# A change to a kernel

A Trainium2 kernel in Tile for eight cores. Each change is traced through the code before it is run; then its result is given, and at the end why.

## The inputs

From the reference program:

~~~python
kernel_name = 'mk_rec_standalone_d1_rec_r8_a6d737'
~~~

The reference program's inputs, by name, type and shape, before any split over the cores:

~~~text
r_x: bfloat16 [1024, 50, 300]
r_label_embedding: bfloat16 [1024, 200, 300]
L0_rec_w1: bfloat16 [300, 8]
L0_rec_b1: bfloat16 [8]
L0_rec_w2: bfloat16 [8, 1]
L0_rec_w3: bfloat16 [300, 8]
L0_rec_b3: bfloat16 [8]
L0_rec_w4: bfloat16 [8, 1]
L0_rec_w5: bfloat16 [600, 300]
L0_rec_b5: bfloat16 [300]
L0_rec_w6: bfloat16 [300, 300]
L0_rec_b6: bfloat16 [300]
L0_rec_w7: bfloat16 [44850, 300]
L0_rec_b7: bfloat16 [300]
L0_rec_w8: bfloat16 [600, 300]
L0_rec_b8: bfloat16 [300]
L0_rec_v: bfloat16 [300, 4]
~~~

## The kernel

This version passes the check below.

~~~python
import numpy as np
import ml_dtypes
import concourse.bass as bass
from concourse import mybir
from concourse.masks import make_identity
dt = mybir.dt
BF = dt.bfloat16
F32 = dt.float32
OP = mybir.AluOpType
AF = mybir.ActivationFunctionType
AX = mybir.AxisListType
S8 = ("core_a", "core_b", "hbm")
GROUPS = [list(range(8))]
E = 300
T, R = 6, 8
PAD = -4294967295.0
SPLIT = [(4, 12)] * 7 + [(5, 5)]
PIECES = ((0, 4), (4, 7), (7, 8))
def input_shard_spec():
    return {"r_x": (S8, None, None), "r_label_embedding": (S8, None, None)}
def _tables():
    blocks = []
    for jb in range(38):
        lo, hi = 1 + R * jb, min(R * jb + R, 299)
        j0 = min(lo, 292)
        for ib in range(50):
            i0 = T * ib
            if i0 >= hi:
                continue
            blocks.append((i0, j0, lo, hi))
    assert len(blocks) <= 1024
    idx = np.zeros((8, 128, 4 + T), np.int32)
    msk = np.zeros((8, 128, T, R), np.float32)
    for n in range(1024):
        c, p = n % 8, n // 8
        i0, j0, lo, hi = blocks[n] if n < len(blocks) else (0, 1, 1, 0)
        idx[c, p, 0], idx[c, p, 1], idx[c, p, 8], idx[c, p, 9] = i0, j0, E + i0, E + j0
        for a in range(T):
            i = i0 + a
            idx[c, p, 2 + a] = i * (599 - i) // 2 + j0 - i - 1
            for t in range(R):
                j = j0 + t
                if lo <= j <= hi and i < j:
                    msk[c, p, a, t] = 1.0
    assert idx.min() >= 0 and idx[:, :, 2:8].max() + R <= 44850
    return idx, msk
def kernel(tc, ins, outs):
    nc = tc.nc
    x, lab, w7 = ins["r_x"], ins["r_label_embedding"], ins["L0_rec_w7"]
    W = {k: ins["L0_rec_" + k] for k in ("w1", "b1", "w2", "w3", "b3", "w4", "w5", "b5", "w6", "b6", "b7", "w8", "b8", "v")}
    idx_np, msk_np = _tables()
    idx_d = nc.inline_tensor(idx_np, name="pair_idx")
    msk_d = nc.inline_tensor(msk_np, name="pair_msk")
    cst = np.zeros((128, 128 + 128), np.float32)
    for p in range(128):
        cst[p, (p % 16) * 8:(p % 16) * 8 + 8] = 1.0
        cst[p, 128 + (p % 8) * 16 + p // 8] = 1.0
    cst_d = nc.inline_tensor(cst.astype(ml_dtypes.bfloat16), name="sel_cst")
    bm_np = np.zeros((100, 2), np.float32)
    bm_np[:50, 0] = 1.0
    bm_np[50:, 1] = 1.0
    bm_d = nc.inline_tensor(bm_np, name="half_msk")
    hdr = [nc.dram_tensor(f"h_all{q}", [2, E, 256], BF) for q in range(2)]
    with (
        tc.sbuf_pool(name="const", bufs=1) as cp,
        tc.sbuf_pool(name="work", bufs=2) as wk,
        tc.psum_pool(name="ps", bufs=1) as pp,
    ):
        mine = [cp.tile([16, hi - lo, 200], BF, name=f"mine{lo}") for lo, hi in PIECES]
        every = [nc.dram_tensor(f"res_all{lo}", [8, hi - lo, 16, 200], BF) for lo, hi in PIECES]
        frs = [cp.tile([128, E], BF, name=f"fr{s}") for s in range(8)]
        with (
            tc.collective(
                replica_groups=GROUPS,
                shared_outs=[h[:, :, :] for h in hdr] + [f[:] for f in frs] + [e[:, :, :, :] for e in every],
                sems=10 + len(PIECES),
            ) as cc,
        ):
            _body(tc, nc, cc, cp, wk, pp, x, lab, w7, W, idx_d, msk_d, cst_d, bm_d, hdr, mine, every, frs, outs)
def _body(tc, nc, cc, cp, wk, pp, x, lab, w7, W, idx_d, msk_d, cst_d, bm_d, hdr, mine, every, frs, outs):
    V, A, G, P, SP = nc.vector, nc.scalar, nc.gpsimd, nc.tensor, nc.sync
    big = lambda nm: wk.tile([128, 25, E], BF, name=nm, tag="big", bufs=4)
    def psum(shape, dtype, nm, tag="mm", bufs=3):
        return pp.tile(shape, dtype, name=nm, tag=tag, bufs=bufs)
    xq = []
    def load_x(q, parts):
        xt = big(f"xt{q}")[0:100, 0:16, :]
        for lo, hi in parts:
            d = SP.dma_start(out=xt[:, lo:hi, :], in_=x[32 * q + 2 * lo:32 * q + 2 * hi].rearrange("(g t) n e -> (t n) g e", t=2))
        xq.append(xt)
        return d
    w13 = cp.tile([100, 2, 3, 8], BF, name="w13")
    w24 = cp.tile([8, 2], BF, name="w24")
    b13 = cp.tile([8, 2], BF, name="b13")
    it = cp.tile([128, 4 + T], dt.int32, name="it")
    with nc.allow_non_contiguous_dma(reason="small weights"):
        for h, (a, b) in enumerate((("w1", "w2"), ("w3", "w4"))):
            A.dma_start(out=w13[:, h], in_=W[a][:, :].rearrange("(c p) t -> p c t", p=100))
        A.dma_start(out=w24[:, 0:1], in_=W["w2"][:, :])
        load_x(0, ((0, 8), (8, 16)))
        SP.dma_start(out=w24[:, 1:2], in_=W["w4"][:, :])
        load_x(1, ((0, 16),))
        pid = G.partition_id()
        G.dma_start(out=it[:], in_=idx_d[bass.ds(pid, 1), :, :].rearrange("a p n -> (a p) n"))
        for h in range(2):
            G.dma_start(out=b13[:, h:h + 1], in_=W["b1" if h == 0 else "b3"][:].rearrange("(t o) -> t o", o=1))
    w5 = cp.tile([100, 6 * E + 28], BF, name="w5")
    SP.dma_start(out=w5[:, 0:6 * E].rearrange("p (c e) -> p c e", c=6), in_=W["w5"][:, :].rearrange("(c p) e -> p c e", p=100))
    load_x(2, ((0, 16),))
    load_x(3, ((0, 16),))
    bm = cp.tile([100, 2], F32, name="bm")
    SP.dma_start(out=bm[:], in_=bm_d[:, :])
    br = cp.tile([9, 100], BF, name="br")
    for k, b in enumerate(("b5", "b6", "b7")):
        SP.dma_start(out=br[3 * k:3 * k + 3, :], in_=W[b][:].rearrange("(c e) -> c e", c=3))
    mk = cp.tile([128, T, R], F32, name="mk")
    pid2 = SP.partition_id()
    SP.dma_start(out=mk[:], in_=msk_d[bass.ds(pid2, 1), :, :, :].rearrange("a p n m -> (a p) n m"))
    cs = cp.tile([128, 256], BF, name="cs")
    SP.dma_start(out=cs[:], in_=cst_d[:, :])
    b8 = cp.tile([1, E], BF, name="b8")
    SP.dma_start(out=b8[:], in_=W["b8"][:].rearrange("(o e) -> o e", o=1))
    w6 = cp.tile([100, 3, E], BF, name="w6")
    SP.dma_start(out=w6[:], in_=W["w6"][:, :].rearrange("(c p) e -> p c e", p=100))
    w8 = cp.tile([100, 6, E], BF, name="w8")
    SP.dma_start(out=w8[:], in_=W["w8"][:, :].rearrange("(c p) e -> p c e", p=100))
    sel = cs[:, 0:128]
    gat = cs[:, 128:256].rearrange("p (g b) -> p g b", g=8)
    lts = []
    st = {}
    def load_label(s_, gate):
        lt = big(f"lt{s_}")
        for lo, hi in ((0, 13), (13, 25)):
            d = SP.dma_start(out=lt[:, lo:hi, :], in_=lab[16 * s_:16 * (s_ + 1), :, :].rearrange("b (g k) u -> (b g) k u", g=8)[:, lo:hi, :])
            if lo == 0:
                tc.add_manual_dep(d.ins, gate.ins.name, mybir.DependencyInfo(mybir.DependencyClass.Sync, mybir.DependencyReason.DATA), reason="keep the DMA queues short for the exchanges")
        lts.append(lt)
    with tc.manual_schedule():
        warm = cp.tile([128, 512], BF, name="warm")
        V.memset(warm[:], 0.0)
        ones = cp.tile([1, 128], BF, name="ones")
        V.memset(ones[:], 1.0)
        ident = cp.tile([128, 128], BF, name="ident")
        make_identity(nc, ident[:])
        idf = cp.tile([100, 100], F32, name="idf")
        make_identity(nc, idf[:])
        V.memset(w5[:, 6 * E:], 0.0)
        xTs = [cp.tile([100, 828], BF, name=f"xT{k}") for k in range(6)]
        for xT in xTs:
            V.memset(xT[:, 800:], 0.0)
        tl = cp.tile([1, 8], F32, name="tl")
        A.activation(tl[:], ones[0:1, 0:8], AF.Exp)
        pw_ = psum([128, 512], F32, "pwarm", "acc", 2)
        def busy(n):
            for _ in range(n):
                P.matmul(pw_[:], lhsT=warm[:, 0:128], rhs=warm[:], start=True, stop=True)
        busy(9)
        pbds = [cp.tile([100, 4, 288], BF, name=f"pbd{q}") for q in range(2)]
        for q in range(2):
            G.memset(pbds[q][:], 0.0)
        vi = cp.tile([128, T * 4], BF, name="vi")
        vj = cp.tile([128, R * 4], BF, name="vj")
        off = lambda k: bass.IndirectOffsetOnAxis(ap=it[:, k:k + 1], axis=0)
        G.indirect_dma_start(out=vi[:], out_offset=None, in_=W["v"][:, :], in_offset=off(0))
        G.indirect_dma_start(out=vj[:], out_offset=None, in_=W["v"][:, :], in_offset=off(1))
        wt = [cp.tile([128, R, E], BF, name=f"wt{a}") for a in range(T)]
        def load_w7(a):
            st["w7", a] = G.indirect_dma_start(out=wt[a][:].rearrange("p r e -> p (r e)"), out_offset=None, in_=w7[:, :], in_offset=off(2 + a))
        for a in range(5):
            load_w7(a)
        gp = cp.tile([128, T, R, 4], F32, name="gp")
        vj4 = vj[:].rearrange("p (r c) -> p r c", c=4)
        for a in range(T):
            G.tensor_tensor(out=gp[:, a], in0=vj4, in1=vi[:, None, a * 4:(a + 1) * 4].to_broadcast([128, R, 4]), op=OP.mult)
        sela = cp.tile([128, 128, 8], BF, name="sela")
        G.tensor_copy(sela[:], ident[:, :, None].to_broadcast([128, 128, 8]))
        gg = cp.tile([128, T, R], F32, name="gg")
        def pair_g():
            V.tensor_reduce(out=gg[:], in_=gp[:], axis=AX.X, op=OP.add)
            V.tensor_tensor(out=gg[:], in0=gg[:], in1=mk[:], op=OP.mult)
        todo = {0: [], 1: [], 2: []}
        for a_ in range(T):
            for t_ in range(R):
                todo[2 if t_ == 6 else 1 if t_ == 4 else 0].append((a_, t_))
        def scale(eng, n):
            for _ in range(min(n, len(todo[eng]))):
                a, t = todo[eng].pop(0)
                o, sc = wt[a][:, t, :], gg[:, a, t:t + 1]
                if eng == 2:
                    G.tensor_scalar(o, o, sc, None, op0=OP.mult)
                elif eng == 1:
                    A.activation(o, o, AF.Copy, scale=sc)
                else:
                    V.tensor_scalar(o, o, sc, None, op0=OP.mult)
        wab = cp.tile([100, 3, 2, 2], BF, name="wab")
        bz = cp.tile([64, 1], F32, name="bz")
        bT = cp.tile([100, 9], F32, name="bT")
        def score_weights():
            pm = psum([128, 512], F32, "pm")
            wT = cp.tile([8, 2, E], BF, name="wT")
            for h in range(2):
                pw = psum([8, 3, 100], BF, "pw")
                for c in range(3):
                    P.transpose(pw[:, c, :], w13[:, h, c, :], ident[0:100, 0:100])
                V.tensor_copy(wT[:, h, :].rearrange("t (c e) -> t c e", c=3), pw[:])
            for h in range(2):
                for c in range(3):
                    P.matmul(pm[0:100, h * 3 + c:h * 3 + c + 1], lhsT=wT[:, h, c * 100:(c + 1) * 100], rhs=w24[:, h:h + 1], start=True, stop=True)
            pmv = pm[0:100, 0:6].rearrange("p (h c) -> p c h", c=3)
            V.tensor_copy(wab[:, :, :, 0], pmv)
            V.tensor_tensor(out=wab[:, :, :, 1], in0=pmv, in1=wab[:, :, :, 0], op=OP.subtract)
        def score_bias():
            b13x = cp.tile([8, 2, 2, 32], BF, name="b13x")
            V.memset(b13x[:], 0.0)
            for h in range(2):
                V.tensor_copy(b13x[:, h, h, :], b13[:, h:h + 1].to_broadcast([8, 32]))
            pm = psum([64, 1], F32, "pmb")
            for h in range(2):
                P.matmul(pm[:], lhsT=b13x[:, h].rearrange("t a b -> t (a b)"), rhs=w24[:, h:h + 1], start=(h == 0), stop=(h == 1))
            V.tensor_copy(bz[:], pm[:])
        def bias_T():
            pbt = psum([100, 9], BF, "pbt")
            P.transpose(pbt[:], br[:], ident[0:9, 0:9])
            V.tensor_copy(bT[:], pbt[:])
        def tr(u):
            q, hf = u // 2, u % 2
            for c in range(3):
                pt = psum([100, 8, 100], BF, "pt", "res", 1) if c == 2 else psum([100, 8, 100], BF, "pt", "tp", 2)
                if c == 2:
                    busy(1)
                for g in range(8):
                    P.transpose(pt[:, g, :], xq[q][:, 8 * hf + g, c * 100:(c + 1) * 100], ident[0:100, 0:100])
                xT = xTs[3 * hf + c][:, 0:800].rearrange("p (g m) -> p g m", g=8)
                if c == 1 and hf == 0:
                    V.tensor_copy(xT, pt[:])
                else:
                    A.copy(xT, pt[:])
        def score(u):
            if u % 4 == 0:
                st["sc", u // 4] = psum([128, 32, 2, 2], F32, "sc")
            sc = st["sc", u // 4]
            for g in range(8):
                for c in range(3):
                    P.matmul(sc[:, 8 * (u % 4) + g], lhsT=xTs[3 * (u % 2) + c][:, g * 100:g * 100 + 128], rhs=wab[:, c].rearrange("p h l -> p (h l)"), start=(c == 0), stop=(c == 2))
        def mask_ops(q):
            xu = xq[q].bitcast(dt.uint16)
            if q % 2 == 0:
                st["am", q // 2] = wk.tile([100, 32], F32, name="am")
                st["zz", q // 2] = wk.tile([100, 2, 2, 32], F32, name="zz")
            am, zz = st["am", q // 2], st["zz", q // 2]
            mm = wk.tile([100, 16, 284], dt.uint16, name="mm", tag="prod")
            flat = mm[:].rearrange("p g n -> p (g n)")
            m1, m2, m3, m4 = [flat[:, 16 * o:16 * (o + n)].rearrange("p (g n) -> p g n", g=16) for o, n in ((0, 150), (150, 76), (226, 38), (264, 20))]
            V.tensor_tensor(out=m1, in0=xu[:, :, 0:150], in1=xu[:, :, 150:300], op=OP.bitwise_or)
            yield
            V.tensor_tensor(out=m2, in0=m1[:, :, 0:76], in1=m1[:, :, 74:150], op=OP.bitwise_or)
            yield
            V.tensor_tensor(out=m3, in0=m2[:, :, 0:38], in1=m2[:, :, 38:76], op=OP.bitwise_or)
            yield
            V.tensor_tensor(out=m4, in0=m3[:, :, 0:20], in1=m3[:, :, 18:38], op=OP.bitwise_or)
            yield
            V.tensor_scalar(m4, m4, 0x7FFF, None, op0=OP.bitwise_and)
            yield
            V.tensor_reduce(out=am[:, 16 * (q % 2):16 * (q % 2) + 16], in_=m4, axis=AX.X, op=OP.max)
            yield
            if q % 2 == 1:
                V.tensor_scalar(zz[:, 1], am[:, None, :].to_broadcast([100, 2, 32]), 0.0, PAD, op0=OP.is_equal, op1=OP.mult)
            yield
        def step(gen, n=1):
            for _ in range(n):
                next(gen, None)
        def zsum(q):
            V.tensor_reduce(out=st["zz", q][:, 0].rearrange("p h g -> p g h"), in_=st["sc", q][0:100], axis=AX.X, op=OP.add)
        def z0(q):
            zz = st["zz", q]
            zt = psum([64, 2, 100], F32, "zt")
            for k in range(2):
                P.transpose(zt[:, k, :], zz[:, k].rearrange("p h g -> p (h g)"), idf[:])
            s = wk.tile([64, 100], F32, name="s")
            A.activation(s[:], zt[:, 0, :], AF.Exp, bias=bz[:])
            st["s", q] = s, zt
        def z1(q):
            s, zt = st["s", q]
            s2 = wk.tile([64, 2, 50], F32, name="s2")
            nm = wk.tile([64, 2], F32, name="nm")
            for t in range(2):
                V.tensor_tensor_reduce(out=s2[:, t], in0=zt[:, 1, 50 * t:50 * t + 50], in1=s[:, 50 * t:50 * t + 50], scale=-1.0, scalar=3.0e38, op0=OP.add, op1=OP.min, accum_out=nm[:, t:t + 1])
            pe = wk.tile([64, 2, 50], F32, name="pe")
            sm = wk.tile([64, 2], F32, name="sm")
            for t in range(2):
                A.activation(pe[:, t, :], s2[:, t], AF.Exp, scale=-1.0, bias=nm[:, t:t + 1], accum_out=sm[:, t:t + 1])
            st["pe", q] = pe, sm
        def z2(q):
            pe, sm = st["pe", q]
            rs = wk.tile([64, 2], F32, name="rs")
            V.reciprocal(rs[:], sm[:])
            pb = wk.tile([64, 2, 50], BF, name="pb")
            V.tensor_tensor(out=pb[:], in0=pe[:], in1=rs[:, :, None].to_broadcast([64, 2, 50]), op=OP.mult)
            st["pb", q] = pb
        def z3(q):
            pb = st["pb", q]
            ptr = psum([100, 2, 32], BF, "ptr")
            P.transpose(ptr[:].rearrange("p h g -> p (h g)"), pb[:].rearrange("p t n -> p (t n)"), ident[0:64, 0:64])
            pv = pbds[q][:].rearrange("p j (i x) -> p j i x", x=36)
            for t in range(2):
                V.tensor_scalar(pv[:, :, :, 2 * t:2 * t + 2], ptr[:].rearrange("p h (j i) -> p j i h", j=4), bm[:, t:t + 1], None, op0=OP.mult)
        def pool_q(q):
            pq = psum([128, E], F32, "pq", "acc", 2)
            for i in range(8):
                for j in range(4):
                    g = 8 * j + i
                    P.matmul(pq[32 * j:32 * j + 32, :], lhsT=pbds[q][:, j, 32 * i:32 * i + 32], rhs=xq[2 * q + g // 16][:, g % 16, :], start=(i == 0), stop=(i == 7), tile_position=(0, 32 * j), skip_group_check=True)
            qs = wk.tile([128, E], BF, name="qs")
            A.copy(qs[:], pq[:])
            st["qs", q] = qs
        def q_tr(q):
            qs = st["qs", q]
            pt = psum([100, 3, 128], BF, "qt")
            for c in range(3):
                P.transpose(pt[:, c, :], qs[:, c * 100:(c + 1) * 100], ident[:])
            qT = wk.tile([100, 2, 3, 64], BF, name="qT")
            pv = pt[:].rearrange("p c (b h) -> p h c b", h=2)
            V.tensor_copy(qT[:, 0], pv[:, 0])
            A.copy(qT[:, 1], pv[:, 1])
            st["qT", q] = qT
        hT = cp.tile([100, 3, 128], BF, name="hT")
        def dense_h(q):
            qT = st["qT", q]
            ph = psum([128, 3, 64], F32, "ph")
            for c in range(3):
                for k in range(6):
                    P.matmul(ph[:, c, :], lhsT=w5[:, k * E + c * 100:k * E + c * 100 + 128], rhs=qT[:, k // 3, k % 3, :], start=(k == 0), stop=(k == 5))
            hq = wk.tile([100, 2, 3, 32], BF, name="hq")
            V.tensor_tensor(out=hq[:].rearrange("p f c b -> p c f b"), in0=ph[0:100].rearrange("p c (f b) -> p c f b", f=2), in1=bT[:, 0:3, None, None].to_broadcast([100, 3, 2, 32]), op=OP.add)
            inc = cc.remote_dma_broadcast_einops(hdr[q][:, :, :].rearrange("f (c p) (r b) -> f c p r b", c=3, r=8), hq[:], remote_sem=cc.sems[q], repeat="R p f c b -> S f c p R b")
            cc.wait_inc(cc.sems[q], inc, acquire=[hdr[q][:, :, :]])
            A.copy(hT[:, :, 64 * q:64 * (q + 1)].rearrange("p c (f b) -> p f c b", f=2), hq[:])
        hab = {}
        def expand(k):
            src = hdr[k // 2][:, :, :].rearrange("f e n -> (f e) n")
            ha = cp.tile([128, T, 256], BF, name=f"ha{k}")
            hb = cp.tile([128, R, 256], BF, name=f"hb{k}")
            o = (8, 9) if k % 2 else (0, 1)
            st["ha", k] = G.indirect_dma_start(out=ha[:].rearrange("p t b -> p (t b)"), out_offset=None, in_=src, in_offset=off(o[0]))
            G.indirect_dma_start(out=hb[:].rearrange("p t b -> p (t b)"), out_offset=None, in_=src, in_offset=off(o[1]))
            hab[k] = ha, hb
        xas = {}
        def make_xa(s_, a):
            q, hf = s_ // 2, s_ % 2
            ha, hb = hab[q]
            xa = wk.tile([128, R, 128], BF, name="xa", bufs=8)
            bv = hb[:].rearrange("p t (r f b) -> p t r f b", r=8, f=2)[:, :, :, hf, :]
            av = ha[:].rearrange("p t (r f b) -> p t r f b", r=8, f=2)[:, :, :, hf, :]
            V.tensor_tensor(out=xa[:].rearrange("p t (r b) -> p t r b", r=8), in0=bv, in1=av[:, a:a + 1].to_broadcast([128, R, 8, 16]), op=OP.mult)
            xas[s_, a] = xa
        ms = [mask_ops(q) for q in range(4)]
        tr(0)
        tr(1)
        busy(1)
        score_weights()
        step(ms[0], 7)
        busy(2)
        score(0)
        busy(1)
        tr(2)
        step(ms[1], 2)
        score(1)
        busy(1)
        tr(3)
        step(ms[1], 5)
        score(2)
        busy(1)
        tr(4)
        step(ms[2], 1)
        score(3)
        zsum(0)
        busy(1)
        tr(5)
        score_bias()
        z0(0)
        step(ms[2], 1)
        z1(0)
        step(ms[2], 2)
        score(4)
        z2(0)
        busy(1)
        tr(6)
        step(ms[2], 3)
        bias_T()
        z3(0)
        score(5)
        busy(1)
        pool_q(0)
        step(ms[3], 1)
        busy(2)
        q_tr(0)
        step(ms[3], 1)
        busy(2)
        dense_h(0)
        expand(0)
        load_w7(5)
        expand(1)
        tr(7)
        step(ms[3], 5)
        pair_g()
        score(6)
        busy(1)
        score(7)
        scale(0, 4)
        zsum(1)
        busy(2)
        z0(1)
        scale(0, 3)
        z1(1)
        scale(0, 4)
        scale(1, 1)
        z2(1)
        busy(8)
        z3(1)
        scale(0, 6)
        scale(1, 2)
        busy(2)
        pool_q(1)
        scale(2, 4)
        busy(3)
        q_tr(1)
        scale(0, 6)
        scale(1, 1)
        busy(2)
        dense_h(1)
        make_xa(0, 0)
        make_xa(0, 1)
        scale(0, 3)
        make_xa(0, 2)
        scale(0, 4)
        make_xa(0, 3)
        scale(0, 6)
        scale(2, 2)
        scale(1, 2)
        expand(2)
        expand(3)
        def cross_mm(s_, a):
            if a == 0:
                st["pf", s_] = psum([128, E], F32, "pf", "acc", 2)
            for t in range(R):
                P.matmul(st["pf", s_][:], lhsT=xas[s_, a][:, t, :], rhs=wt[a][:, t, :], start=(a == 0 and t == 0), stop=(a == T - 1 and t == R - 1))
        def send_f(s_):
            fs = wk.tile([128, E], BF, name="fs")
            A.copy(fs[:], st["pf", s_][:])
            sem = cc.sems[2 + s_]
            inc = cc.remote_dma_broadcast_einops(frs[s_][:], fs[:], remote_sem=sem, rearrange="R (S b) e -> S (R b) e")
            cc.wait_inc(sem, inc, acquire=[frs[s_][:]])
        base = cp.tile([128, E], BF, name="base")
        def make_base():
            f6 = cp.tile([100, 3, 128], BF, name="f6")
            pf6 = psum([100, 3, 128], F32, "pf6")
            for c in range(3):
                for k in range(3):
                    P.matmul(pf6[:, c, :], lhsT=w6[:, k, c * 100:(c + 1) * 100], rhs=hT[:, k, :], start=(k == 0), stop=(k == 2))
            V.tensor_tensor(out=f6[:], in0=pf6[:], in1=bT[:, 3:6, None].to_broadcast([100, 3, 128]), op=OP.add)
            bTb = cp.tile([100, 3], BF, name="bTb")
            V.tensor_copy(bTb[:], bT[:, 6:9])
            pbo = psum([1, E], F32, "pbo")
            for c in range(3):
                P.matmul(pbo[:], lhsT=bTb[:, c:c + 1], rhs=w8[:, 3 + c, :], start=(c == 0), stop=(c == 2))
            bo = cp.tile([1, E], BF, name="bo")
            V.tensor_tensor(out=bo[:], in0=pbo[:], in1=b8[:], op=OP.add)
            st["base"] = f6, bo
        def make_base2():
            f6, bo = st["base"]
            pb = psum([128, E], F32, "pbase")
            for c in range(3):
                P.matmul(pb[:], lhsT=f6[:, c, :], rhs=w8[:, c, :], start=(c == 0), stop=False)
            P.matmul(pb[:], lhsT=ones[:], rhs=bo[:], start=False, stop=True)
            A.copy(base[:], pb[:])
        def out8_a(s_):
            pT = psum([100, 3, 128], F32, "pT")
            for c in range(3):
                P.matmul(pT[:, c, :], lhsT=frs[s_][:, c * 100:(c + 1) * 100], rhs=sel, start=True, stop=True)
            f7 = wk.tile([100, 3, 128], BF, name="f7")
            st["f7i", s_] = A.copy(f7[:], pT[:])
            st["f7", s_] = f7
        def out8_b(s_):
            f7 = st["f7", s_]
            po = psum([128, E], F32, "po")
            P.matmul(po[:], lhsT=sela[:, 16 * s_:16 * s_ + 16, :].rearrange("p b g -> p (b g)"), rhs=base[:], start=True, stop=False)
            for c in range(3):
                P.matmul(po[:], lhsT=f7[:, c, :], rhs=w8[:, 3 + c, :], start=False, stop=(c == 2))
            ob = wk.tile([128, E], BF, name="ob")
            A.copy(ob[:], po[:])
            st["ob", s_] = ob
            st["rr", s_] = wk.tile([128, 25], F32, name="rr", bufs=4)
            st["prod", s_] = wk.tile([128, 16, E], BF, name="prod", tag="prod")
        def lab_pool(s_):
            lt, ob, prod = lts[s_], st["ob", s_], st["prod", s_]
            NA, NP = SPLIT[s_]
            for k in range(NA, NA + NP, 2):
                n = min(2, NA + NP - k)
                G.tensor_tensor(out=prod[:, k:k + n, :], in0=lt[:, k:k + n, :], in1=ob[:, None, :].to_broadcast([128, n, E]), op=OP.mult)
        def lab_mul(s_):
            lt, ob, prod = lts[s_], st["ob", s_], st["prod", s_]
            NA = SPLIT[s_][0]
            V.tensor_tensor(out=prod[:, 0:NA, :], in0=lt[:, 0:NA, :], in1=ob[:, None, :].to_broadcast([128, NA, E]), op=OP.mult)
        def lab_ttr(s_, lo, hi):
            lt, ob, rr = lts[s_], st["ob", s_], st["rr", s_]
            for k in range(25 - hi, 25 - lo):
                junk = wk.tile([128, E], BF, name="junk")
                V.tensor_tensor_reduce(out=junk[:], in0=lt[:, k, :], in1=ob[:], scale=1.0, scalar=0.0, op0=OP.mult, op1=OP.add, accum_out=rr[:, k:k + 1])
        def lab_acc(s_, lo, hi):
            prod, rr = st["prod", s_], st["rr", s_]
            for k in range(lo, hi):
                junk2 = wk.tile([128, E], BF, name="junk2")
                A.activation(junk2[:], prod[:, k, :], AF.Copy, accum_out=rr[:, k:k + 1])
        def finish_lab(s_):
            rb = wk.tile([128, 25], BF, name="rb")
            V.tensor_copy(rb[:], st["rr", s_][:])
            pres = psum([16, 200], F32, "pres", "res", 1)
            for g in range(8):
                P.matmul(pres[:, g * 25:(g + 1) * 25], lhsT=gat[:, g, :], rhs=rb[:], start=True, stop=True)
            for i, (lo, hi) in enumerate(PIECES):
                if lo <= s_ < hi:
                    A.copy(mine[i][:, s_ - lo, :], pres[:])
                if s_ == hi - 1:
                    sem = cc.sems[10 + i]
                    inc = cc.remote_dma_broadcast_einops(every[i][:, :, :, :], mine[i][:], remote_sem=sem, repeat="R p s f -> S R s p f")
                    cc.wait_inc(sem, inc, acquire=[every[i][:, :, :, :]])
                    SP.dma_start(out=outs[0][:, :].rearrange("(r s p) k -> r s (p k)", p=16, s=8)[:, lo:hi, :], in_=every[i][:, :, :, :].rearrange("r s p k -> r s (p k)"))
        make_xa(0, 4)
        make_xa(0, 5)
        load_label(0, st["ha", 0])
        load_label(1, st["ha", 2])
        for s_ in range(8):
            nx = s_ + 1 < 8
            for a in range(T):
                cross_mm(s_, a)
                if a == 0:
                    if s_ >= 3:
                        finish_lab(s_ - 3)
                    if s_ >= 2:
                        lab_ttr(s_ - 2, 6, 9)
                        lab_acc(s_ - 2, 4, 10)
                if nx and a < 4:
                    for k in ((0, 1), (2,), (3,), (4,))[a]:
                        make_xa(s_ + 1, k)
                if a == 3 and s_ == 0:
                    make_base()
                if a == 5 and s_ == 0:
                    make_base2()
                if a == 2 and s_ >= 1:
                    out8_a(s_ - 1)
                    if s_ + 1 < 8:
                        load_label(s_ + 1, st["f7i", s_ - 1])
                    if s_ >= 2:
                        lab_acc(s_ - 2, 10, 13)
                if a == 3 and s_ >= 1:
                    out8_b(s_ - 1)
                    if s_ >= 2:
                        lab_acc(s_ - 2, 13, 16)
                    lab_mul(s_ - 1)
                    lab_pool(s_ - 1)
                    lab_ttr(s_ - 1, 0, 1)
                if a == 4 and nx:
                    make_xa(s_ + 1, 5)
                if a == 4 and s_ >= 1:
                    lab_ttr(s_ - 1, 1, 6)
                    lab_acc(s_ - 1, 0, 4)
            send_f(s_)
        finish_lab(5)
        lab_ttr(6, 6, 9)
        lab_acc(6, 4, 8)
        out8_a(7)
        lab_acc(6, 8, 10)
        out8_b(7)
        lab_mul(7)
        lab_pool(7)
        lab_ttr(7, 0, 15)
        lab_acc(6, 10, 16)
        finish_lab(6)
        lab_acc(7, 0, 10)
        finish_lab(7)
~~~

## The check

Each version is built for the chip and then run in the instruction-level simulator with its race detector on. The run must end, and the outputs must be finite and agree with the reference within bounds. A version can fail by a data race, a semaphore race, a deadlock, NaN or inf, wrong values, a read of memory that it has not written, or a refusal by the build. The simulator fills memory that was never written with NaN and refuses most reads of bytes that still belong to an earlier tile. Tile gives a tile its slot at its first write; tiles of one tag take their slots in the order in which the code first writes them, while other ready work may be reordered; a deadlock over slots is found when the kernel is built. The race detector takes semaphore waits and drains, with what follows from them, as order. Queue order serves between TensorE's matmuls and transposes, except in the row-tile case below; on another engine it does not order a compute instruction's write after an earlier compute instruction's read, whatever the distance. It also counts as data races, when nothing orders them, two engines on one PSUM bank and 32-partition quadrant, reads included; two matmuls from different row tiles of one tiling mode into one bank and quadrant; and two Pool instructions in which different Q7 cores both read or both write the same 16 partitions, the cores being counted from each operand's start partition. A wait on an engine's compute instruction covers its earlier compute instructions. Most reads of SBUF or PSUM bytes last written under another tensor's name are refused, padding included.

## Change 1, to the kernel above

~~~diff
--- before.py
+++ after.py
@@ -14,7 +14,7 @@
 E = 300
 T, R = 6, 8
 PAD = -4294967295.0
-SPLIT = [(4, 12)] * 7 + [(5, 5)]
+SPLIT = [(4, 12)] * 5 + [(4, 10), (5, 6), (6, 6)]
 PIECES = ((0, 4), (4, 7), (7, 8))
 def input_shard_spec():
     return {"r_x": (S8, None, None), "r_label_embedding": (S8, None, None)}
@@ -120,12 +120,12 @@
     SP.dma_start(out=cs[:], in_=cst_d[:, :])
     b8 = cp.tile([1, E], BF, name="b8")
     SP.dma_start(out=b8[:], in_=W["b8"][:].rearrange("(o e) -> o e", o=1))
-    w6 = cp.tile([100, 3, E], BF, name="w6")
-    SP.dma_start(out=w6[:], in_=W["w6"][:, :].rearrange("(c p) e -> p c e", p=100))
-    w8 = cp.tile([100, 6, E], BF, name="w8")
-    SP.dma_start(out=w8[:], in_=W["w8"][:, :].rearrange("(c p) e -> p c e", p=100))
     sel = cs[:, 0:128]
     gat = cs[:, 128:256].rearrange("p (g b) -> p g b", g=8)
+    w6 = cp.tile([100, 3, E], BF, name="w6")
+    w8 = cp.tile([100, 6, E], BF, name="w8")
+    SP.dma_start(out=w6[:], in_=W["w6"][:, :].rearrange("(c p) e -> p c e", p=100))
+    SP.dma_start(out=w8[:], in_=W["w8"][:, :].rearrange("(c p) e -> p c e", p=100))
     lts = []
     st = {}
     def load_label(s_, gate):
@@ -166,22 +166,23 @@
         wt = [cp.tile([128, R, E], BF, name=f"wt{a}") for a in range(T)]
         def load_w7(a):
             st["w7", a] = G.indirect_dma_start(out=wt[a][:].rearrange("p r e -> p (r e)"), out_offset=None, in_=w7[:, :], in_offset=off(2 + a))
-        for a in range(5):
+        for a in range(4):
             load_w7(a)
         gp = cp.tile([128, T, R, 4], F32, name="gp")
-        vj4 = vj[:].rearrange("p (r c) -> p r c", c=4)
-        for a in range(T):
-            G.tensor_tensor(out=gp[:, a], in0=vj4, in1=vi[:, None, a * 4:(a + 1) * 4].to_broadcast([128, R, 4]), op=OP.mult)
         sela = cp.tile([128, 128, 8], BF, name="sela")
-        G.tensor_copy(sela[:], ident[:, :, None].to_broadcast([128, 128, 8]))
         gg = cp.tile([128, T, R], F32, name="gg")
+        def pair_tables():
+            vj4 = vj[:].rearrange("p (r c) -> p r c", c=4)
+            for a in range(T):
+                G.tensor_tensor(out=gp[:, a], in0=vj4, in1=vi[:, None, a * 4:(a + 1) * 4].to_broadcast([128, R, 4]), op=OP.mult)
+            G.tensor_copy(sela[:], ident[:, :, None].to_broadcast([128, 128, 8]))
         def pair_g():
             V.tensor_reduce(out=gg[:], in_=gp[:], axis=AX.X, op=OP.add)
             V.tensor_tensor(out=gg[:], in0=gg[:], in1=mk[:], op=OP.mult)
         todo = {0: [], 1: [], 2: []}
         for a_ in range(T):
             for t_ in range(R):
-                todo[2 if t_ == 6 else 1 if t_ == 4 else 0].append((a_, t_))
+                todo[2 if t_ == 6 else 1 if t_ in (3, 4) else 0].append((a_, t_))
         def scale(eng, n):
             for _ in range(min(n, len(todo[eng]))):
                 a, t = todo[eng].pop(0)
@@ -225,7 +226,7 @@
         def tr(u):
             q, hf = u // 2, u % 2
             for c in range(3):
-                pt = psum([100, 8, 100], BF, "pt", "res", 1) if c == 2 else psum([100, 8, 100], BF, "pt", "tp", 2)
+                pt = psum([100, 8, 100], BF, "pt", *(("tp", 2), ("res", 1), ("tp", 2), ("acc", 2))[(3 * u + c) % 4])
                 if c == 2:
                     busy(1)
                 for g in range(8):
@@ -251,8 +252,13 @@
             mm = wk.tile([100, 16, 284], dt.uint16, name="mm", tag="prod")
             flat = mm[:].rearrange("p g n -> p (g n)")
             m1, m2, m3, m4 = [flat[:, 16 * o:16 * (o + n)].rearrange("p (g n) -> p g n", g=16) for o, n in ((0, 150), (150, 76), (226, 38), (264, 20))]
-            V.tensor_tensor(out=m1, in0=xu[:, :, 0:150], in1=xu[:, :, 150:300], op=OP.bitwise_or)
-            yield
+            if q >= 2:
+                for g in (slice(0, 8), slice(8, 16)):
+                    G.tensor_tensor(out=m1[:, g], in0=xu[:, g, 0:150], in1=xu[:, g, 150:300], op=OP.bitwise_or)
+                yield
+            for g in (slice(0, 8), slice(8, 16)) if q < 2 else ():
+                V.tensor_tensor(out=m1[:, g], in0=xu[:, g, 0:150], in1=xu[:, g, 150:300], op=OP.bitwise_or)
+                yield
             V.tensor_tensor(out=m2, in0=m1[:, :, 0:76], in1=m1[:, :, 74:150], op=OP.bitwise_or)
             yield
             V.tensor_tensor(out=m3, in0=m2[:, :, 0:38], in1=m2[:, :, 38:76], op=OP.bitwise_or)
@@ -355,90 +361,70 @@
             xas[s_, a] = xa
         ms = [mask_ops(q) for q in range(4)]
         tr(0)
+        step(ms[0], 1)
         tr(1)
-        busy(1)
         score_weights()
-        step(ms[0], 7)
         busy(2)
         score(0)
         busy(1)
+        step(ms[0], 1)
         tr(2)
+        step(ms[0], 2)
+        score(1)
+        busy(1)
+        tr(3)
+        step(ms[0], 4)
+        score(2)
+        busy(1)
         step(ms[1], 2)
-        score(1)
-        busy(1)
-        tr(3)
-        step(ms[1], 5)
-        score(2)
-        busy(1)
         tr(4)
-        step(ms[2], 1)
+        score_bias()
+        step(ms[1], 6)
         score(3)
         zsum(0)
+        step(ms[2], 1)
+        step(ms[3], 1)
+        pair_tables()
         busy(1)
         tr(5)
-        score_bias()
         z0(0)
-        step(ms[2], 1)
         z1(0)
-        step(ms[2], 2)
         score(4)
         z2(0)
         busy(1)
         tr(6)
-        step(ms[2], 3)
+        z3(0)
         bias_T()
-        z3(0)
+        busy(1)
+        pool_q(0)
+        step(ms[2], 2)
         score(5)
         busy(1)
-        pool_q(0)
-        step(ms[3], 1)
-        busy(2)
         q_tr(0)
-        step(ms[3], 1)
+        step(ms[2], 2)
         busy(2)
         dense_h(0)
         expand(0)
-        load_w7(5)
+        for a in range(4, T):
+            load_w7(a)
         expand(1)
+        step(ms[2], 3)
         tr(7)
-        step(ms[3], 5)
         pair_g()
+        step(ms[3], 8)
         score(6)
         busy(1)
         score(7)
-        scale(0, 4)
         zsum(1)
+        scale(0, 5)
         busy(2)
         z0(1)
-        scale(0, 3)
+        scale(0, 5)
         z1(1)
-        scale(0, 4)
-        scale(1, 1)
-        z2(1)
-        busy(8)
-        z3(1)
-        scale(0, 6)
-        scale(1, 2)
-        busy(2)
-        pool_q(1)
-        scale(2, 4)
-        busy(3)
-        q_tr(1)
-        scale(0, 6)
-        scale(1, 1)
-        busy(2)
-        dense_h(1)
-        make_xa(0, 0)
-        make_xa(0, 1)
-        scale(0, 3)
-        make_xa(0, 2)
-        scale(0, 4)
-        make_xa(0, 3)
-        scale(0, 6)
-        scale(2, 2)
-        scale(1, 2)
-        expand(2)
-        expand(3)
+        scale(0, 5)
+        scale(1, 6)
+        scale(2, 3)
+        busy(10)
         def cross_mm(s_, a):
             if a == 0:
                 st["pf", s_] = psum([128, E], F32, "pf", "acc", 2)
@@ -503,12 +489,12 @@
             V.tensor_tensor(out=prod[:, 0:NA, :], in0=lt[:, 0:NA, :], in1=ob[:, None, :].to_broadcast([128, NA, E]), op=OP.mult)
         def lab_ttr(s_, lo, hi):
             lt, ob, rr = lts[s_], st["ob", s_], st["rr", s_]
-            for k in range(25 - hi, 25 - lo):
+            for k in range(max(25 - hi, sum(SPLIT[s_])), 25 - lo):
                 junk = wk.tile([128, E], BF, name="junk")
                 V.tensor_tensor_reduce(out=junk[:], in0=lt[:, k, :], in1=ob[:], scale=1.0, scalar=0.0, op0=OP.mult, op1=OP.add, accum_out=rr[:, k:k + 1])
         def lab_acc(s_, lo, hi):
             prod, rr = st["prod", s_], st["rr", s_]
-            for k in range(lo, hi):
+            for k in range(lo, min(hi, sum(SPLIT[s_]))):
                 junk2 = wk.tile([128, E], BF, name="junk2")
                 A.activation(junk2[:], prod[:, k, :], AF.Copy, accum_out=rr[:, k:k + 1])
         def finish_lab(s_):
@@ -525,31 +511,64 @@
                     inc = cc.remote_dma_broadcast_einops(every[i][:, :, :, :], mine[i][:], remote_sem=sem, repeat="R p s f -> S R s p f")
                     cc.wait_inc(sem, inc, acquire=[every[i][:, :, :, :]])
                     SP.dma_start(out=outs[0][:, :].rearrange("(r s p) k -> r s (p k)", p=16, s=8)[:, lo:hi, :], in_=every[i][:, :, :, :].rearrange("r s p k -> r s (p k)"))
-        make_xa(0, 4)
-        make_xa(0, 5)
-        load_label(0, st["ha", 0])
-        load_label(1, st["ha", 2])
+        def at_0():
+            make_xa(0, 0)
+            make_xa(0, 1)
+        def at_00():
+            z2(1)
+            z3(1)
+            make_xa(0, 2)
+        def at_01():
+            pool_q(1)
+            scale(0, 5)
+            scale(1, 2)
+            scale(2, 1)
+            make_xa(0, 3)
+        def at_02():
+            q_tr(1)
+            scale(0, 5)
+            scale(1, 2)
+            scale(2, 1)
+            make_xa(0, 4)
+        def at_03():
+            dense_h(1)
+            scale(0, 5)
+            scale(1, 2)
+            scale(2, 1)
+            make_xa(0, 5)
+            load_label(0, st["w7", 4])
+        at_0()
+        hooks = {(0, 0): at_00, (0, 1): at_01, (0, 2): at_02, (0, 3): at_03, (1, 5): lambda: expand(2), (2, 5): lambda: expand(3)}
         for s_ in range(8):
             nx = s_ + 1 < 8
             for a in range(T):
                 cross_mm(s_, a)
+                hooks.get((s_, a), lambda: None)()
                 if a == 0:
                     if s_ >= 3:
                         finish_lab(s_ - 3)
                     if s_ >= 2:
-                        lab_ttr(s_ - 2, 6, 9)
+                        lab_ttr(s_ - 2, 6, 25)
                         lab_acc(s_ - 2, 4, 10)
-                if nx and a < 4:
+                if nx and s_ == 0:
+                    if a == 4:
+                        make_xa(1, 0)
+                    if a == 5:
+                        for k in range(1, 4):
+                            make_xa(1, k)
+                elif s_ == 1 and a == 0:
+                    make_xa(1, 4)
+                    make_xa(1, 5)
+                if nx and a < 4 and s_ > 0:
                     for k in ((0, 1), (2,), (3,), (4,))[a]:
                         make_xa(s_ + 1, k)
-                if a == 3 and s_ == 0:
+                if a == 5 and s_ == 0:
                     make_base()
-                if a == 5 and s_ == 0:
+                if a == 1 and s_ == 1:
                     make_base2()
                 if a == 2 and s_ >= 1:
                     out8_a(s_ - 1)
-                    if s_ + 1 < 8:
-                        load_label(s_ + 1, st["f7i", s_ - 1])
+                    load_label(s_, st["f7i", s_ - 1])
                     if s_ >= 2:
                         lab_acc(s_ - 2, 10, 13)
                 if a == 3 and s_ >= 1:
@@ -559,22 +578,22 @@
                     lab_mul(s_ - 1)
                     lab_pool(s_ - 1)
                     lab_ttr(s_ - 1, 0, 1)
-                if a == 4 and nx:
+                if a == 4 and nx and s_ > 0:
                     make_xa(s_ + 1, 5)
                 if a == 4 and s_ >= 1:
-                    lab_ttr(s_ - 1, 1, 6)
+                    lab_ttr(s_ - 1, 1, 6 if nx else 10)
                     lab_acc(s_ - 1, 0, 4)
             send_f(s_)
         finish_lab(5)
-        lab_ttr(6, 6, 9)
+        lab_ttr(6, 10, 25)
         lab_acc(6, 4, 8)
         out8_a(7)
         lab_acc(6, 8, 10)
         out8_b(7)
         lab_mul(7)
         lab_pool(7)
-        lab_ttr(7, 0, 15)
+        lab_ttr(7, 0, 25)
         lab_acc(6, 10, 16)
         finish_lab(6)
-        lab_acc(7, 0, 10)
+        lab_acc(7, 0, 25)
         finish_lab(7)
~~~

### Trace

1. Hunks in order.
- `SPLIT`: slots 5, 6 and 7 become (4,10), (5,6), (6,6).
- The `w6`/`w8` tiles and loads move below `sel`/`gat`, still on SP.
- `load_w7` runs for 0..3 early. The gp products and the `sela` copy go into `pair_tables()`.
- `todo`: t=3 moves from VectorE to ScalarE.
- `tr`: pt rotates over PSUM tags tp, res, tp, acc.
- `mask_ops`: m1 is done in two halves, on GpSimd for q>=2.
- The opening schedule is reordered. The second half of the pooling moves into hooks inside the cross loop.
- `lab_ttr`/`lab_acc` are clipped by `sum(SPLIT[s_])`.
- `make_xa`, `make_base`, `load_label` and `expand(2)`/`expand(3)` get new places; the tail ranges are changed.

2. w6/w8: is either read before its load? First reads are in `make_base` and `make_base2`, far later. Same names, same bytes; closed.

3. `pair_tables`: does anyone read gp or sela earlier? `pair_g()` comes after `tr(7)`, and `pair_tables()` after `zsum(0)`. sela is first read in `out8_b(0)`. `vj4` is now local, with no other user.

4. `load_w7`: `for a in range(4, T)` runs after `expand(0)`, giving wt[4] and wt[5]. Are they scaled or multiplied sooner? Counts: todo[0] holds t in {0,1,2,5,7}, 30 items; todo[1] t in {3,4}, 12; todo[2] six. Before the loop come 15, 6 and 3, exactly a=0..2. at_01, at_02 and at_03 each take 5, 2 and 1, which are a=3, a=4 and a=5. `cross_mm(0,3)` comes after at_01, `cross_mm(0,4)` after at_02, `cross_mm(0,5)` after at_03. Totals are 30, 12 and 6, so every weight row is scaled once before its matmul.

5. pt rotation: can the acc tag jam? It has two slots. pwarm holds one until the last `busy(10)`, leaving one for acc pts (index 3, then 7, 11...), pq(0) and more pts. Each pt is released by its copy to xT, which waits on its transposes and on earlier scores. If slots went strictly round, the second acc tile after pwarm would need pwarm's slot while busy still uses it. The before-code has that same pattern (pwarm, pq0, pq1, then `busy(3)`) and builds, so a free slot is taken. res has one slot, freed by the copy, and pres comes much later. pt is 8*100*2 = 1600 bytes, one bank; all 800 columns are written before the copy reads them. Total banks: 3+2+1+2 = 8.

6. xT reuse: tr(u) overwrites the xTs that score(u-2) read. Order: tr0, tr1, score0, tr2, score1, tr3, score2, tr4, score3, tr5, score4, tr6, score5, tr7, score6, score7. Each overwrite follows its reader, and each score finds its own u.

7. mask generators: for q<2 there are 8 yields. ms[0] takes 1+1+2+4 = 8; ms[1] takes 2+6 = 8, finishing zz[:,1] before `z0(0)`. For q>=2 there are 7: ms[2] takes 1+2+2+3, ms[3] takes 1+8. ms[2] starts first, so `st["am",1]` exists for ms[3]. ms[3] ends before `zsum(1)` and `z0(1)`. The prod tag has two slots: mm0 and mm1 are finished when mm2 and mm3 are first written, and mm2 and mm3 are finished before prod of slot 0. No slot cycle.

8. Is the new GpSimd operand legal? `G.tensor_tensor(out=m1[:, g], ... op=OP.bitwise_or)` takes uint16 in SBUF only, partitions 0..99. The Trainium skill bars GpSimd from PSUM, and describes its elementwise `tensor_tensor`. Whether a 16-bit bitwise op is accepted there the Trainium skill does not say. Both halves put partition 16k on the same core, so no two cores share 16 partitions. The OR is expected bit-exact; this remains an open risk for H, or F if it went through fp32 (an fp32 OR makes no sense, so a refusal is likelier). The next reader, VectorE's m2, is a tracked dependency across engines.

9. mm tag, three slots: pw, pw, pm, then sc0 held to `zsum(0)`. pmb is copied out while sc0 is live. zt0 is freed by z1(0). sc1 is held from score(4) to `zsum(1)`, with ptr, pbt, qt and ph passing through two other slots, each evacuated by an earlier-placed copy. zt1 is read by `z1(1)`, then ptr, qt, ph, pf6, pbo, pbase. No tile waits on a later instruction of its own queue.

10. xa with 8 slots: (0,0),(0,1) before the loop; (0,2)..(0,5) after cross a=0..3, each before its use at a=2..5. (1,0) comes after a=4 and (1,1..3) after a=5. The ninth, (1,2), reuses (0,0), already multiplied. At s=1 a=0: (1,4), (1,5), (2,0), (2,1) reuse (0,2)..(0,5), all issued. At s=1 a=1, (2,2) reuses (1,0). Tables: (1,*) needs hab[0]; (2,*),(3,*) need hab[1]; (4,*) is made at s=3, after `expand(2)` at (1,5); (6,*) at s=5, after `expand(3)` at (2,5). hdr[1] is broadcast and waited for in at_03.

11. make_base at (0,5) follows `dense_h(1)` in at_03, so all of hT is written. `make_base2` at (1,1) precedes `out8_b(0)` at (1,3). Second-half chain: z2/z3 at (0,0), pool_q at (0,1), q_tr at (0,2), dense_h at (0,3), in dependency order. The open pf(0) group has its own bank, so the interleaved start=True matmuls cannot clear its bits: the Trainium skill limits that clearing to one bank and the written quadrants.

12. Labels: lt0 is loaded at (0,3), gated on `st["w7", 4]`, already issued. lt1..lt7 load at (s,2), one step before `lab_mul(s-1)` needs lts[s-1]; append order matches. The big tag has four slots: lt0..lt3 replace xt0..xt3, the last read in `pool_q(1)` at (0,1). lt4, at s=4, replaces lt0, finished at s=2. The output DMA of piece 0 on SP at s=6 waits for peers, before lt6 and lt7 are issued; peers send piece 0 without needing lt6, so no cycle.

13. Result columns. Slots 0..4 (sum 16): ttr 24, 19..23, 16..18; acc 0..15. Slot 5 (sum 14): ttr 24, 19..23, 14..18; acc 0..13 through the four calls. Slot 6 (sum 11): ttr 24, then (1,10) gives 15..23, then (10,25) gives 11..14; acc 0..3, 4..7, 8..9, 10. Slot 7 (sum 12): ttr 12..24, acc 0..11. Pool for slot 6 writes 5..10 and for slot 7 writes 6..11, so acc never reads unwritten prod. All 25 rr columns are set before each `finish_lab`. ob has two slots: slot s-2's last read at (s,0) is before ob s-1 at (s,3).

14. Weighing: no race, slot cycle or missing column was found. The riskiest new access is GpSimd's uint16 OR into m1, ordered for VectorE's m2 by its tile dependency; its legality has no printed line against it. The acc sharing closes with pwarm's last use in `busy(10)`. The forecast is a pass, with a refusal as the main alternative.

Verdict before the run: it passes the check (chance of passing: 77 in 100).

### Result

The version passed the check.

## Why change 1 passed

A near version read memory that it had not written, or went out of bounds:

~~~text
concourse.bass_interp.WorkerFailure: Worker process crashed during simulation: 1 (exit code 1), 2 (exit code 1), 3 (exit code 1), 4 (exit code 1), 5 (exit code 1), 6 (exit code 1), 7 (exit code 1)
Worker 1 raised RuntimeError: Attempt to read data for sbuf tensor prod_1957 (id: 313) accessed memory that's potentially conflicting with
- prod_1650 (line 474, id: 237)
(The other workers' errors are in this exception's `raised`, and on stderr.)
~~~

From that version to this one (the hunks that bear on the fault; 10 others are left out):

~~~diff
--- before.py
+++ after.py
@@ -485,10 +490,10 @@
         def lab_ttr(s_, lo, hi):
             lt, ob, rr = lts[s_], st["ob", s_], st["rr", s_]
-            for k in range(25 - hi, 25 - lo):
+            for k in range(max(25 - hi, sum(SPLIT[s_])), 25 - lo):
                 junk = wk.tile([128, E], BF, name="junk")
                 V.tensor_tensor_reduce(out=junk[:], in0=lt[:, k, :], in1=ob[:], scale=1.0, scalar=0.0, op0=OP.mult, op1=OP.add, accum_out=rr[:, k:k + 1])
         def lab_acc(s_, lo, hi):
             prod, rr = st["prod", s_], st["rr", s_]
-            for k in range(lo, hi):
+            for k in range(lo, min(hi, sum(SPLIT[s_]))):
                 junk2 = wk.tile([128, E], BF, name="junk2")
                 A.activation(junk2[:], prod[:, k, :], AF.Copy, accum_out=rr[:, k:k + 1])
@@ -546,5 +549,5 @@
                         finish_lab(s_ - 3)
                     if s_ >= 2:
-                        lab_ttr(s_ - 2, 6, 9)
+                        lab_ttr(s_ - 2, 6, 25)
                         lab_acc(s_ - 2, 4, 10)
                 if nx and s_ == 0:
@@ -580,9 +582,9 @@
                     make_xa(s_ + 1, 5)
                 if a == 4 and s_ >= 1:
-                    lab_ttr(s_ - 1, 1, 6)
+                    lab_ttr(s_ - 1, 1, 6 if nx else 10)
                     lab_acc(s_ - 1, 0, 4)
             send_f(s_)
         finish_lab(5)
-        lab_ttr(6, 6, 9)
+        lab_ttr(6, 10, 25)
         lab_acc(6, 4, 8)
         out8_a(7)
@@ -591,7 +593,7 @@
         lab_mul(7)
         lab_pool(7)
-        lab_ttr(7, 0, 15)
+        lab_ttr(7, 0, 25)
         lab_acc(6, 10, 16)
         finish_lab(6)
-        lab_acc(7, 0, 10)
+        lab_acc(7, 0, 25)
         finish_lab(7)
~~~

The place most open to failure was the shortened `SPLIT` beside fixed column ranges. Slot 5 has `(4, 10)`: `lab_mul` and `lab_pool` write prod columns 0..13. The loop still calls `lab_acc(s_ - 2, 13, 16)`, which names 13, 14 and 15. `for k in range(lo, min(hi, sum(SPLIT[s_])))` stops at 13. `lab_ttr(s_ - 2, 6, 25)`, whose lower end is `max(25 - hi, sum(SPLIT[s_]))`, supplies 14..18, so every rr column is written.

No hunk shown changes `SPLIT`, so the near version had the same one, but with `range(lo, hi)`. Slot 5 then read columns 14 and 15, never written under its tile name. With two buffers under tag prod, those bytes last belonged to slot 3's prod. The message names a read of `prod_1957` conflicting with `prod_1650`; that these are slots 5 and 3 is likely. Slot 6 had the same fault in columns 11..15. Slot 7 did not: it wrote 0..11 and read 0..9.

The deciding rule is the checker's: most reads of SBUF or PSUM bytes last written under another tensor's name are refused. In the kernel before change 1, `(4, 12)` made the sum 16 for slots 0 to 6, which protected the unclipped range.

On a chip. No chip run of this version is shown, and a pass in the simulator leaves that open.

The trace in hindsight. The forecast was right, and step 13 decided it: its column counts for slots 0 to 7 recount correctly and name the read of unwritten prod that the near version hit.

Step 12 is false in "one step before `lab_mul(s-1)` needs lts[s-1]": the load at (s,2) brings lt s, first used by `lab_mul(s)` at (s+1,3), or in the tail for lt7, while lts[s-1] was loaded at (s-1,2), or at (0,3) for lt0. The conclusion stands. Step 10 is wrong in "waited for in at_03": `cc.wait_inc` there only declares the count, and the gathers of `expand(2)` and `expand(3)`, which read `hdr[1]`, are what wait for it; its order of the tables stands.

Step 8 left open whether GpSimd accepts a uint16 `bitwise_or`; its remark on fp32 was a guess. The pass settles that the build and simulator accept it. Step 14 ranks that access as riskiest; the near run points to the clipped prod ranges instead.

To carry over. When a per-slot work split is shortened while its consumers keep literal column ranges, compare for each slot the columns written with those each consumer reads, and check that the other consumer covers the columns dropped.
